# A change to a kernel

A Trainium2 kernel in Tile for eight cores. Each change is traced through the code before it is run; then its result is given, and at the end why.

## The inputs

From the reference program:

~~~python
kernel_name = 'mk_adj_resnorm_d1_adj_r2_3157d2'
~~~

The reference program's inputs, by name, type and shape, before any split over the cores:

~~~text
x: bfloat16 [64, 128, 512]
adj: bfloat16 [64, 128, 128]
L0_gnn_n2e_q_w: bfloat16 [512, 512]
L0_gnn_n2e_q_b: bfloat16 [512]
L0_gnn_n2e_k_w: bfloat16 [512, 512]
L0_gnn_n2e_k_b: bfloat16 [512]
L0_gnn_n2e_v_w: bfloat16 [512, 512]
L0_gnn_n2e_v_b: bfloat16 [512]
L0_gnn_e2n_q_w: bfloat16 [512, 512]
L0_gnn_e2n_q_b: bfloat16 [512]
L0_gnn_e2n_k_w: bfloat16 [512, 512]
L0_gnn_e2n_k_b: bfloat16 [512]
L0_gnn_e2n_v_w: bfloat16 [512, 512]
L0_gnn_e2n_v_b: bfloat16 [512]
L0_gnn_norm1_g: bfloat16 [512]
L0_gnn_norm1_b: bfloat16 [512]
L0_gnn_norm2_g: bfloat16 [512]
L0_gnn_norm2_b: bfloat16 [512]
L0_gnn_norm3_g: bfloat16 [512]
L0_gnn_norm3_b: bfloat16 [512]
L0_gnn_ffn_w1: bfloat16 [2048, 512]
L0_gnn_ffn_b1: bfloat16 [2048]
L0_gnn_ffn_w2: bfloat16 [512, 2048]
L0_gnn_ffn_b2: bfloat16 [512]
~~~

## The kernel

This version passes the check below.

~~~python
from contextlib import ExitStack
from concourse import mybir
from concourse.libnrt import (
    TRN2_NUM_CORES_PER_NODE as NODE,
    PhysicalAddress,
    get_dma_mask_from_physical,
    logical_to_physical_core_id,
)
from concourse.masks import make_identity
BF = mybir.dt.bfloat16
F32 = mybir.dt.float32
ALU = mybir.AluOpType
ACT = mybir.ActivationFunctionType
NG = 8
PG = 2
NP = NG // PG
P = 128
T = PG * P
D = 512
H = 8
MASK = -1.0e30
EPS = 1e-5
PRE = "L0_gnn_"
def input_shard_spec():
    spec = {
        "x": (("core_a", "core_b", "hbm"), None, None),
        "adj": (("core_a", "core_b", "hbm"), None, None),
    }
    for w in ("n2e_v_w", "e2n_q_w", "e2n_k_w", "e2n_v_w", "ffn_w1", "ffn_w2"):
        spec[PRE + w] = (("core_a", "core_b"), "hbm")
    return spec
def bc_mid(ap, n):
    return ap.unsqueeze(1).to_broadcast([ap.shape[0], n, ap.shape[1]])
def route(logical, src_rank, dst_rank, node_id_4):
    base = logical - logical % 8
    me = logical_to_physical_core_id(base + src_rank, node_id_4)
    peer = logical_to_physical_core_id(base + dst_rank, node_id_4)
    pa = PhysicalAddress.from_phys(peer)
    return pa.pnc, pa.rid, get_dma_mask_from_physical(me, peer)
def arms_count():
    every = [[route(k, k % 8, 0, par) for k in range(NODE) if k % 8] for par in (0, 1)]
    return NODE if every[0] == every[1] else 4 * NODE
BIAS = {'av': 1, 'st': 1, 'q1': 0, 'nt': -1, 's0': -20, 'eT': 0, 'z': -3, 'rs': -10, 'v2': 0, 'nfT': 0, 'f1': 1, 'xtb': -20, 'y': 5, 'o': 3, 'b': 1, 'hT': -5, 'rc': -1, 'nf': -20, 'xT': -20, 'nfb': -5, 'f2': 0, 'pr': 3, 'n': 10, 'm0': 1, 'mv': -5, 'xs': 0, 'k1': -5, 'q2': -5, 'v1': -1, 'k2': 0, 'r': -3, 'pt': 1, 'pts': 0, 'm1': 1}
def kind_of(t):
    k = t.writes[0] if t.writes else None
    if isinstance(k, tuple):
        if isinstance(k[0], tuple):
            return "b" if k[1] == "b" else k[1]
        return k[2] if len(k) == 3 and isinstance(k[2], str) else k[0]
    return None
class Task:
    __slots__ = ("costs", "fn", "reads", "writes", "prio", "dma", "stage", "deps", "start", "end", "eng", "left", "users", "table", "ready")
class Plan:
    HOP = 0.12
    def __init__(self, pools, reserve):
        self.free = {k: list(v) for k, v in pools.items()}
        self.reserve = reserve
        self.tasks, self.writers, self.need, self.nuse, self.where = [], {}, {}, {}, {}
        self.readers = {}
    def buf(self, key, pool, n=1):
        self.need[key] = (pool, n)
        self.nuse[key] = 0
        return key
    def add(self, costs, fn, r=(), w=(), prio=0, dma=None, after=(), table=None, ready=0.0):
        t = Task()
        t.costs, t.fn, t.reads, t.writes, t.dma, t.table, t.ready = costs, fn, tuple(r), tuple(w), dma, table, ready
        t.stage = prio
        t.prio = (prio + BIAS.get(kind_of(t), 0), len(self.tasks))
        t.deps = set(after)
        for k in t.reads:
            t.deps.update(self.writers.get(k, ()))
        for k in t.writes:
            if k in t.reads:
                t.deps.update(self.readers.get(k, ()))
        t.deps.discard(t)
        for k in t.reads:
            self.readers.setdefault(k, []).append(t)
        for k in t.writes:
            self.writers.setdefault(k, []).append(t)
        for k in set(t.reads) | set(t.writes):
            if k in self.nuse:
                self.nuse[k] += 1
        t.start = t.end = t.eng = None
        self.tasks.append(t)
        return t
    def simulate(self):
        import heapq
        pending = sorted(self.tasks, key=lambda t: t.prio)
        users = {}
        for t in self.tasks:
            t.left = len(t.deps)
            for d in t.deps:
                users.setdefault(d, []).append(t)
        at = {t: t.ready for t in self.tasks}
        ready = [t for t in pending if t.left == 0]
        busy, order = {}, []
        dma_free, table, queues = 0.0, "exp", {}
        now, wake, release = 0.0, [0.0], []
        alloc = set()
        nuse = dict(self.nuse)
        done = 0
        stages = sorted({t.stage for t in self.tasks})
        count = {s: 0 for s in stages}
        for t in self.tasks:
            count[t.stage] += 1
        first = 0
        ticks = {}
        TICK, PHASE = 3.413, 1.69
        while done < len(self.tasks):
            if not wake:
                left = [t for t in self.tasks if t.start is None]
                raise RuntimeError(f"stuck: {[(t.prio, t.reads, t.writes) for t in left[:6]]} {[ (k, len(v)) for k, v in self.free.items()]}")
            now = heapq.heappop(wake)
            while release and release[0][0] <= now + 1e-9:
                _, _, t = heapq.heappop(release)
                for k in set(t.reads) | set(t.writes):
                    if k in nuse:
                        nuse[k] -= 1
                        if nuse[k] == 0:
                            self.free[self.need[k][0]].extend(self.where[k])
            again = True
            while again:
                again = False
                blocked = set()
                for t in ready:
                    if at[t] > now + 1e-9:
                        continue
                    engs = [(c, e) for e, c in t.costs.items() if busy.get(e, 0.0) <= now + 1e-9]
                    if not engs:
                        continue
                    want = {}
                    for k in t.writes:
                        if k in self.need and k not in alloc:
                            p, n = self.need[k]
                            want[p] = want.get(p, 0) + n
                    spare = {p: self.reserve(p, t.stage, self.stage_now) for p in want}
                    if any(len(self.free[p]) < n + spare[p] or p in blocked for p, n in want.items()):
                        if all(spare[p] == 0 for p in want):
                            blocked.update(want)
                        continue
                    c, e = min(engs)
                    if t.table and t.table != table:
                        c += 1.28
                        table = t.table
                    for k in t.writes:
                        if k in self.need and k not in alloc:
                            p, n = self.need[k]
                            self.where[k] = [self.free[p].pop(0) for _ in range(n)]
                            alloc.add(k)
                    if e == "PE":
                        k = int((now - PHASE) // TICK)
                        hot = ticks.get(k - 1, 0.0) >= 3060
                        rate = (2400 if ticks.get(k - 2, 0.0) < 3060 else 1950) if hot else 1200
                        cols = c * 1950
                        c = cols / rate
                        ticks[k] = ticks.get(k, 0.0) + cols
                    count[t.stage] -= 1
                    t.start, t.eng, t.end = now, e, now + c
                    fin = t.end
                    if t.dma:
                        if len(queues.setdefault(e, [])) >= 8:
                            t.end = max(t.end, queues[e][-8] + c)
                        dma_free = max(dma_free, t.end + t.dma[0]) + t.dma[1]
                        fin = dma_free + 0.9
                        queues[e].append(fin)
                    busy[e] = t.end
                    order.append(t)
                    done += 1
                    heapq.heappush(wake, t.end)
                    heapq.heappush(release, (t.end + self.HOP, len(order), t))
                    heapq.heappush(wake, t.end + self.HOP)
                    ready.remove(t)
                    for u in users.get(t, ()):
                        hop = 0.0 if e == "PE" and "PE" in u.costs else self.HOP
                        at[u] = max(at[u], fin + hop)
                        u.left -= 1
                        if u.left == 0:
                            ready.append(u)
                            heapq.heappush(wake, at[u])
                    ready.sort(key=lambda x: x.prio)
                    again = True
                    break
            while first < len(stages) - 1 and count[stages[first]] == 0:
                first += 1
            self.stage_now = stages[first]
        self.total = max(t.end for t in order)
        return order
    stage_now = 0
TABLES = [("A1", 5), ("A1", 7), ("A1", 6), ("A1", 0), ("A1", 2), ("A1", 3), ("A2", 2), ("A1", 1), ("A2", 1), ("A2", 0), ("A2", 3), ("A1", 4), ("A2", 6), ("F", 0), ("F", 1), ("A2", 7), ("A2", 4), ("A2", 5), ("F", 2), ("F", 3), ("F", 6), ("F", 7), ("F", 4), ("F", 5)]
def gates(exps, gelus):
    prev, cur, kind = [], [], None
    for name, n in TABLES:
        if (name == "F") != kind:
            prev, cur, kind = cur, [], name == "F"
        new = [t for (q, f), t in gelus.items() if 2 * q + f // 4 == n] if kind else [t for (w, g, par, h2), t in exps.items() if (w, g) == (name, n)]
        for t in new:
            t.deps.update(prev)
        cur = cur + new
def to_rank0(tc, cc, sems, first, srcs, recvs, slot, outs):
    nc = tc.nc
    for arm in tc.SwitchCoreId([mybir.EngineType.Pool, mybir.EngineType.SP], n=arms_count()):
        rank = arm.logical % 8
        logical = arm.logical % NODE
        if rank:
            pid, rid, mask = route(logical, rank, 0, arm.node_id_4)
            for sem, src, recv in zip(sems, srcs, recvs):
                cc.remote_dma(slot(recv, rank - 1), src, remote_sem=cc.sems[sem], pid=pid, routing_id=rid, dma_engine_mask=mask)
        else:
            if first:
                cc.wait_entry_barrier(synchronizes=[recvs[0]])
            total = sum(route(logical, r, 0, arm.node_id_4)[2].bit_count() for r in range(1, 8))
            for src, (own, rest) in zip(srcs, outs):
                nc.sync.dma_start(own, src)
            for sem, recv, (own, rest) in zip(sems, recvs, outs):
                cc.wait_inc(cc.sems[sem], total, acquire=[recv])
                nc.sync.dma_start(rest, recv)
STAGE = {("L1", 0): 4, ("L1", 3): 10, ("A1", 0): 20, ("L1", 2): 28, ("L2", 0): 31, ("A1", 3): 34, ("A1", 2): 39, ("L1", 1): 40, ("A1", 1): 41, ("L2", 1): 42, ("A2", 0): 52, ("A2", 1): 56, ("F", 0): 57, ("L2", 3): 58, ("L2", 2): 61, ("A2", 3): 65, ("F", 1): 71, ("A2", 2): 76, ("F", 3): 86, ("F", 2): 96}
ORDER = list(STAGE)
NSLOT = 46
EXP_HEADS = 4
def kernel(tc, ins, outs):
    nc = tc.nc
    out = outs[0]
    I = {k[len(PRE):]: v for k, v in ins.items() if k.startswith(PRE)}
    x_d, adj_d = ins["x"], ins["adj"]
    groups = [list(range(8))]
    lastp = [n // 2 for kind, n in TABLES if kind == "F"][-1]
    last2 = [lastp * PG + gl for gl in range(PG)]
    last_a2 = [n // PG for kind, n in TABLES if kind == "A2"][-1]
    te, ve, se, ge = nc.tensor, nc.vector, nc.scalar, nc.gpsimd
    es = ExitStack()
    es2 = ExitStack()
    const = es.enter_context(tc.tile_pool(name="const", bufs=1))
    psp = es.enter_context(tc.psum_pool(name="psp", bufs=1))
    banks = [psp.tile([P, 512], F32, name=f"bank{i}") for i in range(8)]
    slots = [const.tile([P, 1024], BF, name=f"slot{i}") for i in range(NSLOT)]
    ident = const.tile([P, P], BF, name="ident")
    neghalf = const.tile([P, 1], F32, name="neghalf")
    epscol = const.tile([P, 1], F32, name="epscol")
    sqpre = const.tile([P, 1], F32, name="sqpre")
    xs = const.tile([P, NG, D], BF, name="xs")
    nn = const.tile([P, NG, D], BF, name="nn")
    mb = const.tile([P, NG, P], BF, name="mb")
    mbT = const.tile([P, NG, P], BF, name="mbT")
    wqk = const.tile([P, 8, D], BF, name="wqk")
    wq, wk = wqk[:, 0:4, :], wqk[:, 4:8, :]
    recv = [const.tile([P, 8, 4 * P], BF, name=f"wg{i}") for i in range(2)]
    recv += [const.tile([P, 8, 8 * P], BF, name=f"wg{i}") for i in (2, 3)]
    vecs = const.tile([48, P], BF, name="vecs")
    bcol = const.tile([P, 48], F32, name="bcol")
    bcolb = const.tile([P, 48], BF, name="bcolb")
    rownames = ["n2e_v_b", "e2n_v_b", "norm2_g", "norm2_b", "ffn_b2", "norm3_g", "norm3_b"]
    rows = {v: const.tile([P, D], BF, name="row_" + v) for v in rownames}
    orecv = {g: nc.dram_tensor(f"orecv{g}", [7, P, D], BF) for g in range(NG) if g not in last2}
    orecv[last2[0]], orecv[last2[1]] = recv[0][:, 0:7, :], wqk[:, 0:7, :]
    out_t = out.rearrange("(r g) n d -> g n r d", g=NG)
    out_v = out.rearrange("(r g) n d -> g r n d", g=NG)
    vrow = {}
    vlist = ["n2e_q_b", "n2e_k_b", "e2n_q_b", "e2n_k_b", "norm1_g", "norm1_b", "norm2_g", "norm2_b"]
    for i, v in enumerate(vlist):
        vrow[v] = 4 * i
    def reserve(pool, stage, now):
        ahead = stage - now
        if pool == "S":
            return 0 if ahead < 20 else (8 if ahead < 40 else 12)
        return 0 if ahead < 10 else (2 if ahead < 20 else 3)
    plan = Plan({"S": slots, "B": banks}, reserve)
    where = plan.where
    def S(key, i=0):
        return where[key][i]
    def bank(key, i=0):
        return where[key][i]
    def f32(t):
        return t[:].bitcast(F32)
    def b16(t):
        return t[:].bitcast(BF)
    def add(costs, fn, **kw):
        return plan.add(costs, fn, **kw)
    def eng_copy(e, o, i):
        if e == "ACT":
            se.copy(o, i)
        else:
            ve.tensor_copy(o, i)
    st = 0
    def dma(o, i, lat, w, prio=0):
        add({"SP": 0.37}, lambda e: nc.sync.dma_start(o(), i), w=w, prio=prio, dma=(0.8, lat))
    def ident_fn(e):
        make_identity(nc, ident[:])
        ge.memset(neghalf[:], -0.5)
        ge.memset(epscol[:], EPS)
    add({"Pool": 2.2}, ident_fn, w=["ident"], prio=0)
    def xload(a, b, prio):
        dma(lambda: xs[:, a:b, :], x_d[a:b].rearrange("g n d -> n g d"), 0.39 * (b - a), [("xs", g) for g in range(a, b)], prio=prio)
    for k in ("natq", "natk"):
        plan.buf(k, "S", 2)
    plan.buf("adjs", "S")
    for k in ("nat4", "nat1", "nat2"):
        plan.buf(k, "S")
    wq_v = I["n2e_q_w"].rearrange("(h a p) d -> h p a d", h=2, p=P)
    wk_v = I["n2e_k_w"].rearrange("(h a p) d -> h p a d", h=2, p=P)
    def v3(t, a):
        return t[:].rearrange("p (a d) -> p a d", a=a)
    wn4 = ["n2e_v_w", "e2n_q_w", "e2n_k_w", "e2n_v_w"]
    xload(0, 1, 0)
    xload(1, 2, 0)
    dma(lambda: v3(S("natq", 0), 2), wq_v[0], 0.8, ["natq0", "natq"])
    dma(lambda: v3(S("natq", 1), 2), wq_v[1], 0.8, ["natq1", "natq"])
    for i, v in enumerate(vlist[:2]):
        dma(lambda i=i: vecs[4 * i:4 * i + 4, :], I[v].rearrange("(c p) -> c p", p=P), 0.01, ["vecs0"])
    dma(lambda: v3(S("natk", 0), 2), wk_v[0], 0.8, ["natk0", "natk"])
    for i in range(2):
        dma(lambda i=i: S("nat4")[:, i * 256:(i + 1) * 256], I[wn4[i]][:, :], 0.2, ["nat4a", "nat4"])
    dma(lambda: v3(S("natk", 1), 2), wk_v[1], 0.8, ["natk1", "natk"])
    dma(lambda: v3(S("adjs"), 8), adj_d.rearrange("g i j -> i g j"), 1.46, ["adjs"])
    xload(2, 4, 0)
    def load_row(v, prio, ready):
        add({"Pool": 0.6}, lambda e: ge.dma_start(rows[v][:], I[v][:].unsqueeze(0).to_broadcast([P, D])), w=["row_" + v], prio=prio, dma=(1.3, 0.4), ready=ready)
    load_row("n2e_v_b", 1, 6.0)
    for i in range(2, 4):
        dma(lambda i=i: S("nat4")[:, i * 256:(i + 1) * 256], I[wn4[i]][:, :], 0.2, ["nat4b", "nat4"])
    xload(4, 8, 0)
    for i, v in list(enumerate(vlist))[2:]:
        dma(lambda i=i: vecs[4 * i:4 * i + 4, :], I[v].rearrange("(c p) -> c p", p=P), 0.01, ["vecs"])
    dma(lambda: vecs[32:48, :], I["ffn_b1"].rearrange("(c p) -> c p", p=P), 0.02, ["vecs"])
    dma(lambda: v3(S("nat1"), 4), I["ffn_w1"].rearrange("(i p) c -> p i c", p=P), 0.8, ["nat1"])
    dma(lambda: S("nat2")[:], I["ffn_w2"][:, :], 0.8, ["nat2"])
    def tr8(srcs, dst, r, w, prio, key, split=False):
        n = len(srcs)
        plan.buf(key, "B")
        def pe(e):
            t = b16(bank(key))
            for i, s in enumerate(srcs):
                te.transpose(t[:, i * P:(i + 1) * P], s(), ident[:])
        add({"PE": 0.07 * n}, pe, r=list(r) + ["ident"], w=[key], prio=prio)
        add({"DVE": 0.6 if n == 8 else 0.33, "ACT": 0.9 if n == 8 else 0.48},
            lambda e: eng_copy(e, dst(), b16(bank(key))[:, 0:n * P].rearrange("p (c a k) -> p c a k", k=P, a=2) if split else
                               b16(bank(key))[:, 0:n * P].rearrange("p (a k) -> p a k", k=P)), r=[key], w=w, prio=prio)
    def x_transpose(p, prio):
        plan.buf(("xT", p), "S")
        for gl in range(PG):
            g = p * PG + gl
            tr8([lambda g=g, c=c: xs[:, g, c * P:(c + 1) * P] for c in range(4)],
                lambda p=p, gl=gl: v3(S(("xT", p)), 4)[:, :, gl * P:(gl + 1) * P], [("xs", g)], [("xT", p)], prio, ("xtb", g))
    def w_full(nat, dst, name, h, prio):
        tr8([lambda a=a, c=c: v3(S(nat, h), 2)[:, a, c * P:(c + 1) * P] for c in range(4) for a in range(2)],
            lambda: dst[:, :, h * 256:(h + 1) * 256].rearrange("p c (a k) -> p c a k", k=P), [f"{nat}{h}", nat], [f"{name}{h}"], prio, (name, "b", h), split=True)
    send = ["send0", "send1", "send2", "send3"]
    for s in send:
        plan.buf(s, "S")
    cc = [None]
    def gather(i, prio):
        def fn(e):
            inc = cc[0].remote_dma_broadcast_einops(recv[i][:], S(send[i])[:, 0:recv[i].shape[2]], remote_sem=cc[0].sems[i], repeat="R p f -> S p R f")
            cc[0].wait_inc(cc[0].sems[i], inc, acquire=[recv[i][:]])
        add({"Pool": 0.3}, fn, r=[send[i]], w=[f"wg{i}"], prio=prio, dma=(1.5, 2.9 if i < 2 else 5.8))
    plan.buf("warmb", "B")
    plan.buf("zero", "S")
    add({"DVE": 0.35}, lambda e: ve.memset(S("zero")[:, 0:512], 0.0), w=["zero"], prio=-5)
    def warm(e):
        for _ in range(6):
            te.matmul(bank("warmb")[:], S("zero")[:, 0:P], S("zero")[:, 0:512], start=True, stop=True)
    add({"PE": 1.58}, warm, r=["zero"], w=["warmb"], prio=-5)
    x_transpose(0, 0)
    w_full("natq", wq, "wq", 0, 0)
    w_full("natq", wq, "wq", 1, 1)
    w_full("natk", wk, "wk", 0, 1)
    w_full("natk", wk, "wk", 1, 2)
    tr8([lambda w=w, j=j: S("nat4")[:, w * 256 + j * P:w * 256 + (j + 1) * P] for w in (0, 1) for j in range(2)],
        lambda: v3(S("send0"), 8)[:, 0:4, :], ["nat4a"], ["send0"], -1, "s0b")
    gather(0, -1)
    tr8([lambda w=w, j=j: S("nat4")[:, w * 256 + j * P:w * 256 + (j + 1) * P] for w in (2, 3) for j in range(2)],
        lambda: v3(S("send1"), 8)[:, 0:4, :], ["nat4b"], ["send1"], 21, "s1b")
    gather(1, 21)
    tr8([lambda i=i, j=j: v3(S("nat1"), 4)[:, i, j * P:(j + 1) * P] for i in range(4) for j in range(2)],
        lambda: v3(S("send2"), 8), ["nat1"], ["send2"], 41, "s2b")
    gather(2, 41)
    tr8([lambda j=j: S("nat2")[:, j * P:(j + 1) * P] for j in range(8)],
        lambda: v3(S("send3"), 8), ["nat2"], ["send3"], 42, "s3b")
    gather(3, 42)
    for k in ("nat4a", "nat4b"):
        for t in plan.readers[k]:
            t.reads += ("nat4",)
            plan.nuse["nat4"] += 1
    def bcol_part(lo, hi, key, name, prio):
        plan.buf(("bt", lo), "B")
        add({"PE": 0.07}, lambda e: te.transpose(b16(bank(("bt", lo)))[:, 0:48], vecs[:], ident[0:48, 0:48]) if lo else
            te.transpose(b16(bank(("bt", lo)))[:, 0:8], vecs[0:8, :], ident[0:8, 0:8]), r=[key, "ident"], w=[("bt", lo)], prio=prio)
        def cp(e):
            ve.tensor_copy(bcol[:, lo:hi], b16(bank(("bt", lo)))[:, lo:hi])
            if lo:
                ve.tensor_copy(bcolb[:], b16(bank(("bt", lo)))[:, 0:48])
        add({"DVE": 0.2 if lo else 0.08}, cp, r=[("bt", lo)], w=[name], prio=prio)
    bcol_part(0, 8, "vecs0", "bcol0", 0)
    bcol_part(8, 48, "vecs", "bcol", 22)
    def mask_T(hf):
        key = ("mt", hf)
        plan.buf(key, "B")
        sl = slice(hf * 4, hf * 4 + 4)
        def pe(e):
            for g in range(4):
                te.transpose(b16(bank(key))[:, g * P:(g + 1) * P], v3(S("adjs"), 8)[:, hf * 4 + g, :], ident[:])
        add({"PE": 0.28}, pe, r=["adjs", "ident"], w=[key], prio=6)
        add({"DVE": 0.34}, lambda e: ve.tensor_scalar(mbT[:, sl, :], b16(bank(key))[:, 0:512].rearrange("p (a k) -> p a k", k=P), 0.0, MASK, ALU.is_le, ALU.mult),
            r=[key], w=[("mbT", hf)], prio=6)
    mask_T(0)
    mask_T(1)
    add({"Pool": 3.6}, lambda e: ge.tensor_scalar(mb[:], v3(S("adjs"), 8), 0.0, MASK, ALU.is_le, ALU.mult), r=["adjs"], w=["mb"], prio=25, ready=22.0)
    for i in (1, 2, 3):
        if i > 1:
            x_transpose(i, STAGE["L1", i] - 8)
        else:
            x_transpose(i, 8)
    for i, v in enumerate(rownames[1:]):
        load_row(v, 26, 18.0 + 2 * i)
    def wblk(w):
        return recv[(w - 1) // 2], ((w - 1) % 2) * 2
    def wT(w, c, a):
        if w == 0:
            return wq[:, c, a * P:(a + 1) * P]
        if w == -1:
            return wk[:, c, a * P:(a + 1) * P]
        r, o = wblk(w)
        blk = o + c % 2
        return r[:, 2 * a + c // 2, blk * P:(blk + 1) * P]
    def wTrow(w, c):
        r, o = wblk(w)
        blk = o + c % 2
        return r[:, c // 2::2, blk * P:(blk + 1) * P]
    def w1T(c, f):
        blk = (f % 4) * 2 + c % 2
        return recv[2][:, 2 * (f // 4) + c // 2, blk * P:(blk + 1) * P]
    def w2Trow(f):
        return recv[3][:, f // 8::2, (f % 8) * P:(f % 8 + 1) * P]
    WK = {0: "wq", -1: "wk", 1: "wg0", 2: "wg0", 3: "wg1s", 4: "wg1s"}
    plan.buf("fk", "B")
    plan.buf("fv", "B")
    plan.buf("betab", "S")
    kb0, g10, b10 = vrow["e2n_k_b"], vrow["norm1_g"], vrow["norm1_b"]
    def fold_k(e):
        for a in range(4):
            for c in range(4):
                te.matmul(bank("fk")[:, a:a + 1], wT(3, c, a), bcolb[:, b10 + c:b10 + c + 1], start=(c == 0), stop=(c == 3), skip_group_check=True)
    def fold_v(e):
        for c in range(4):
            te.matmul(bank("fv")[:].rearrange("p (a k) -> p a k", a=4), v3(S("betab"), 8)[:, c, :], wTrow(4, c), start=(c == 0), stop=(c == 3))
    def scale_w(e, c):
        w = recv[1][:, c // 2::2, :].rearrange("p s (w j k) -> p s w j k", w=2, j=2)[:, :, :, c % 2, :]
        ge.tensor_scalar(w, w, bcol[:, g10 + c:g10 + c + 1], None, ALU.mult)
    add({"Pool": 1.1}, lambda e: ge.tensor_copy(v3(S("betab"), 8)[:, 0:4, :], bcolb[:, b10:b10 + 4].unsqueeze(2).to_broadcast([P, 4, P])), r=["bcol"], w=["betab"], prio=30)
    tk = add({"PE": 0.38}, fold_k, r=["wg1", "bcol"], w=["fk"], prio=40)
    tv = add({"PE": 1.055}, fold_v, r=["wg1", "betab"], w=["fv"], prio=40)
    add({"DVE": 0.13}, lambda e: ve.tensor_tensor(bcol[:, kb0:kb0 + 4], bank("fk")[:, 0:4], bcol[:, kb0:kb0 + 4], ALU.add), r=["fk", "bcol"], w=["bcolk"], prio=40)
    add({"DVE": 0.605}, lambda e: ve.tensor_tensor(rows["e2n_v_b"][:], bank("fv")[:], rows["e2n_v_b"][:], ALU.add), r=["fv", "row_e2n_v_b"], w=["row2"], prio=40)
    for c in range(4):
        add({"Pool": 2.2}, lambda e, c=c: scale_w(e, c), r=["wg1", "bcol"], w=["wg1s"], prio=41, after=[tk, tv])
    def lin_T(w, bname, src, key, prio):
        b0 = vrow[bname]
        bk = "bcol0" if b0 < 8 else ("bcolk" if w == 3 else "bcol")
        plan.buf(key, "S")
        for a2 in range(2):
            pk = (key, "b", a2)
            plan.buf(pk, "B")
            def pe(e, a2=a2, pk=pk):
                pt = bank(pk)[:].rearrange("p (a t) -> p a t", a=2)
                for a1 in range(2):
                    a = a2 * 2 + a1
                    for c in range(4):
                        te.matmul(pt[:, a1, :], wT(w, c, a), v3(S(src), 4)[:, c, :], start=(c == 0), stop=(c == 3), skip_group_check=True)
            def ev(e, a2=a2, pk=pk):
                pt = bank(pk)[:].rearrange("p (a t) -> p a t", a=2)
                dst = v3(S(key), 4)
                for a1 in range(2):
                    a = a2 * 2 + a1
                    bias = bcol[:, b0 + a:b0 + a + 1]
                    if e == "ACT":
                        se.activation(dst[:, a, :], pt[:, a1, :], ACT.Identity, bias=bias)
                    else:
                        ve.tensor_scalar(dst[:, a, :], pt[:, a1, :], bias, None, ALU.add)
            add({"PE": 1.055}, pe, r=[src, WK[w] + (str(a2) if w <= 0 else "")], w=[pk], prio=prio)
            add({"ACT": 0.72, "DVE": 0.8}, ev, r=[pk, bk], w=[key], prio=prio)
    def lin_V(w, brow, src, key, prio):
        plan.buf(key, "S")
        for gl in range(PG):
            pk = (key, "b", gl)
            plan.buf(pk, "B")
            def pe(e, gl=gl, pk=pk):
                for c in range(4):
                    te.matmul(bank(pk)[:].rearrange("p (a k) -> p a k", a=4), v3(S(src), 4)[:, c, gl * P:(gl + 1) * P], wTrow(w, c), start=(c == 0), stop=(c == 3))
            add({"PE": 1.055}, pe, r=[src, WK[w]], w=[pk], prio=prio)
            add({"DVE": 0.605}, lambda e, gl=gl, pk=pk: ve.tensor_tensor(v3(S(key), 2)[:, gl, :], bank(pk)[:], rows[brow][:], ALU.add),
                r=[pk, "row2" if w == 4 else "row_" + brow], w=[key], prio=prio)
    def rstd_act(sm, key, prio):
        add({"ACT": 0.2}, lambda e: se.activation(sm[:, 8:9], sm[:, 7:8], ACT.Sqrt, bias=epscol[:]), r=[(key, "mv"), "sqrt"], w=[(key, "vv")], prio=prio, table="sqrt")
        add({"DVE": 0.07}, lambda e: ve.reciprocal(sm[:, 9:10], sm[:, 8:9]), r=[(key, "vv")], w=[(key, "rs")], prio=prio)
    def stats_tail(src, sk, sm, key, prio):
        add({"DVE": 0.6}, lambda e: ve.bn_stats(sm[:, 0:6], src()), r=[sk], w=[(key, "st")], prio=prio)
        add({"DVE": 0.075}, lambda e: ve.bn_aggr(sm[:, 6:8], sm[:, 0:6]), r=[(key, "st")], w=[(key, "mv")], prio=prio)
        rstd_act(sm, key, prio)
    def stats(src, sk, sm, key, prio):
        box = {}
        def g(e):
            ge.tensor_scalar(sm[:, 8:9], sm[:, 7:8], EPS, None, ALU.add)
            ge.tensor_tensor(sm[:, 9:10], sm[:, 8:9], neghalf[:], ALU.pow)
            if box.get("user") and box["user"].eng == "ACT":
                ge.tensor_scalar(sm[:, 10:11], sm[:, 6:7], sm[:, 9:10], -1.0, ALU.mult, ALU.mult)
        add({"DVE": 0.6}, lambda e: ve.bn_stats(sm[:, 0:6], src()), r=[sk], w=[(key, "st")], prio=prio)
        add({"DVE": 0.075}, lambda e: ve.bn_aggr(sm[:, 6:8], sm[:, 0:6]), r=[(key, "st")], w=[(key, "mv")], prio=prio)
        add({"Pool": 0.85}, g, r=[(key, "mv"), "ident"], w=[(key, "rs")], prio=prio)
        return box
    def normalize(e, o, i, sm):
        if e == "ACT":
            se.activation(o, i, ACT.Identity, bias=sm[:, 10:11], scale=sm[:, 9:10])
        else:
            ve.tensor_scalar(o, i, sm[:, 6:7], sm[:, 9:10], ALU.subtract, ALU.mult)
    exps = {}
    gelus = {}
    def attn(which, p, gl, q, k, v, mask, mk, dkey, prio):
        g = p * PG + gl
        tsl = slice(gl * P, (gl + 1) * P)
        K = lambda n: (which, g, n)
        sm = const.tile([P, 36], F32, name=f"sm_{which}_{g}")
        for par in range(2):
            plan.buf(K(f"s{par}"), "B")
            plan.buf(K(f"m{par}"), "S")
        plan.buf(K("pr"), "S")
        plan.buf(K("pt"), "B")
        plan.buf(K("pts"), "S")
        plan.buf(K("av"), "B")
        plan.buf(K("r"), "S")
        def f_s(e):
            kT, qT = v3(S(k), 4), v3(S(q), 4)
            for hh in range(4):
                for par in range(2):
                    sl = slice(par * 64, par * 64 + 64)
                    te.matmul(bank(K(f"s{par}"))[:, hh * P:(hh + 1) * P], qT[sl, hh, tsl], kT[sl, hh, tsl], start=True, stop=True, skip_group_check=True)
        add({"PE": 0.40}, f_s, r=[q, k], w=[K("s0"), K("s1")], prio=prio)
        for par in range(2):
            for h2 in range(0, 4, EXP_HEADS):
                hs = range(h2, h2 + EXP_HEADS)
                def f_m(e, par=par, hs=hs):
                    m = f32(S(K(f"m{par}")))
                    s = bank(K(f"s{par}"))
                    for hh in hs:
                        i = 2 * hh + par
                        ve.tensor_tensor_reduce(m[:, hh * P:(hh + 1) * P], s[:, hh * P:(hh + 1) * P], mask[:, g, :], -0.125, 3.0e38, ALU.add, ALU.min, sm[:, 12 + i:13 + i])
                def f_e(e, par=par, hs=hs):
                    m = f32(S(K(f"m{par}")))
                    pr = v3(S(K("pr")), 8)
                    for hh in hs:
                        i = 2 * hh + par
                        se.activation(pr[:, i, :], m[:, hh * P:(hh + 1) * P], ACT.Exp, bias=sm[:, 12 + i:13 + i], scale=-1.0, accum_out=sm[:, 20 + i:21 + i])
                add({"DVE": 0.21 * EXP_HEADS}, f_m, r=[K(f"s{par}"), mk], w=[K(f"m{par}"), K(f"mm{par}{h2}")], prio=prio)
                exps[which, g, par, h2] = add({"ACT": 0.386 * EXP_HEADS}, f_e, r=[K(f"mm{par}{h2}")], w=[K("pr"), K(f"e{par}")], prio=prio, table="exp")
            for h2 in range(0, 4, EXP_HEADS):
                t = exps[which, g, par, h2]
                t.reads += (K(f"m{par}"),)
                plan.nuse[K(f"m{par}")] += 1
        for par in range(2):
            def f_t(e, par=par):
                pr = v3(S(K("pr")), 8)
                t = b16(bank(K("pt")))
                for hh in range(4):
                    i = 2 * hh + par
                    te.transpose(t[:, i * P:(i + 1) * P], pr[:, i, :], ident[:])
            add({"PE": 0.27}, f_t, r=[K(f"e{par}")], w=[K("pt")], prio=prio)
        for t in plan.writers[K("pt")]:
            t.reads += (K("pr"),)
            plan.nuse[K("pr")] += 1
        add({"DVE": 0.6, "ACT": 0.9}, lambda e: eng_copy(e, S(K("pts"))[:], b16(bank(K("pt")))), r=[K("pt")], w=[K("pts")], prio=prio)
        add({"DVE": 0.1}, lambda e: ve.reciprocal(sm[:, 28:36], sm[:, 20:28]), r=[K("e0"), K("e1")], w=[K("rc")], prio=prio)
        def f_av(e):
            for i in range(8):
                te.matmul(bank(K("av"))[:, i * 64:(i + 1) * 64], v3(S(K("pts")), 8)[:, i, :], v3(S(v), 2)[:, gl, i * 64:(i + 1) * 64], start=True, stop=True, skip_group_check=True)
        add({"PE": 0.28}, f_av, r=[K("pts"), v], w=[K("av")], prio=prio)
        add({"DVE": 0.61}, lambda e: ve.tensor_tensor(f32(S(K("r"))).rearrange("p (h d) -> p h d", h=8), bank(K("av"))[:].rearrange("p (h d) -> p h d", h=8),
                                                      sm[:, 28:36].unsqueeze(2).to_broadcast([P, 8, 64]), ALU.mult),
            r=[K("av"), K("rc")], w=[K("r")], prio=prio)
        def f_x(e):
            (ge if e == "Pool" else ve).tensor_tensor(f32(S(K("r"))), f32(S(K("r"))), xs[:, g, :], ALU.add)
        add({"Pool": 1.11}, f_x, r=[K("r"), ("xs", g)], w=[K("r")], prio=prio)
        box = stats(lambda: f32(S(K("r"))), K("r"), sm, K("ln"), prio)
        if which == "A1":
            plan.buf(K("n"), "S")
            ndst = lambda: S(K("n"))[:, 0:D]
        else:
            ndst = lambda: nn[:, g, :]
        box["user"] = add({"DVE": 0.46, "ACT": 0.8}, lambda e: normalize(e, ndst(), f32(S(K("r"))), sm), r=[K("r"), (K("ln"), "rs")], w=[K("n")], prio=prio)
        plan.buf(K("nt"), "B")
        def f_nt(e):
            for c in range(4):
                te.transpose(b16(bank(K("nt")))[:, c * P:(c + 1) * P], ndst()[:, c * P:(c + 1) * P], ident[:])
        if which == "A1":
            nkey, ev = K("n"), None
        elif p != last_a2:
            nkey, ev = K("nf"), None
            add({"Pool": 2.22}, lambda e: (ge.tensor_tensor(nn[:, g, :], nn[:, g, :], rows["norm2_g"][:], ALU.mult),
                                           ge.tensor_tensor(nn[:, g, :], nn[:, g, :], rows["norm2_b"][:], ALU.add)),
                r=[K("n"), "row_norm2_b", "row_norm2_g"], w=[K("nf")], prio=prio)
        else:
            nkey, ev = K("n"), 1
        g0, b0 = vrow["norm2_g"], vrow["norm2_b"]
        def f_ev(e):
            dst = v3(S(dkey), 4)
            for c in range(4):
                i = b16(bank(K("nt")))[:, c * P:(c + 1) * P]
                if e == "ACT":
                    se.activation(dst[:, c, tsl], i, ACT.Identity, bias=bcol[:, b0 + c:b0 + c + 1], scale=bcol[:, g0 + c:g0 + c + 1])
                else:
                    ve.tensor_scalar(dst[:, c, tsl], i, bcol[:, g0 + c:g0 + c + 1], bcol[:, b0 + c:b0 + c + 1], ALU.mult, ALU.add)
        add({"PE": 0.27}, f_nt, r=[nkey, "ident"], w=[K("nt")], prio=prio)
        if ev:
            add({"DVE": 1.0, "ACT": 1.15}, f_ev, r=[K("nt"), "bcol"], w=[dkey], prio=prio)
            add({"Pool": 2.22}, lambda e: (ge.tensor_tensor(nn[:, g, :], nn[:, g, :], rows["norm2_g"][:], ALU.mult),
                                           ge.tensor_tensor(nn[:, g, :], nn[:, g, :], rows["norm2_b"][:], ALU.add)),
                r=[K("n"), "row_norm2_b", "row_norm2_g"], w=[K("n"), K("nf")], prio=prio + 8)
        else:
            add({"DVE": 0.33, "ACT": 0.48}, lambda e: eng_copy(e, v3(S(dkey), 4)[:, :, tsl], b16(bank(K("nt")))[:, 0:D].rearrange("p (c k) -> p c k", c=4)),
                r=[K("nt")], w=[dkey], prio=prio)
    oc, sqt = [None], [None]
    def ffn_out(g, K, sm, pr, z, tail=False):
        sm2 = const.tile([P, 36], F32, name=f"sm_G_{g}")
        add({"DVE": 0.67}, lambda e: ve.scalar_tensor_tensor(z(), z(), sm[:, 9:10], xs[:, g, :], ALU.mult, ALU.add),
            r=[K("y"), K("t1"), (K("l3"), "rs"), ("xs", g)], w=[K("y"), K("z")], prio=pr)
        if tail:
            stats_tail(z, K("z"), sm2, K("l4"), pr)
            box = {}
        else:
            box = stats(z, K("z"), sm2, K("l4"), pr)
        halves = [slice(0, D // 2), slice(D // 2, D)] if g == last2[1] else [slice(0, D)]
        box["user"] = add({"DVE": 0.46} if tail else {"DVE": 0.46, "ACT": 0.8}, lambda e: [normalize(e, nn[:, g, c], z()[:, c], sm2) for c in halves], r=[K("y"), (K("l4"), "rs")], w=[K("o")], prio=pr)
        def f_send(e):
            first = oc[0] is None
            if first:
                es2.close()
                oc[0] = es.enter_context(tc.collective(replica_groups=groups, shared_outs=[o if i in last2 else o[:] for i, o in orecv.items()], sems=NG + 1))
            o = orecv[g]
            if g not in last2:
                to_rank0(tc, oc[0], [g], first, [nn[:, g, :]], [o[:]], lambda v, r: v[r], [(out_v[g][0], out_v[g][1:8])])
            elif g == last2[0]:
                to_rank0(tc, oc[0], [g], False, [nn[:, g, :]], [o], lambda v, r: v[:, r, :], [(out_t[g][:, 0, :], out_t[g][:, 1:8, :])])
            else:
                cs = [slice(i * D // 2, (i + 1) * D // 2) for i in range(2)]
                to_rank0(tc, oc[0], [g, NG], False, [nn[:, g, c] for c in cs], [o[:, :, c] for c in cs], lambda v, r: v[:, r, :],
                         [(out_t[g][:, 0, c], out_t[g][:, 1:8, c]) for c in cs])
        add({"Pool": 0.9}, f_send, r=[K("o"), "wg0", "wg1", "wg2", "wg3"], w=[("sent", g)], prio=pr + 2)
    def ffn_last(p, g, gl, K, sm, pr):
        st = const.tile([P, 24], F32, name=f"sm_last{g}")
        plan.buf(K("f3"), "B")
        CH = [("f2", 0, 3), ("f3", 3, 4)]
        for b, a0, a1 in CH:
            def pe(e, b=b, a0=a0, a1=a1):
                o = bank(K(b))[:, 0:(a1 - a0) * P]
                te.matmul(o, ident[:], nn[:, g, a0 * P:a1 * P], start=True, stop=False, skip_group_check=True)
                for f in range(16):
                    te.matmul(o.rearrange("p (a k) -> p a k", k=P), v3(S(("hT", p, f // 4)), 4)[:, f % 4, gl * P:(gl + 1) * P], w2Trow(f)[:, a0:a1, :],
                              start=False, stop=(f == 15), skip_group_check=True)
            add({"PE": 1.12 * (a1 - a0)}, pe, r=[("hT", p, f4) for f4 in range(4)] + ["wg3", "ident", ("A2", g, "nfb")], w=[K(b)], prio=pr)
            for a in range(a0, a1):
                add({"DVE": 0.2}, lambda e, a=a, a0=a0, b=b: ve.bn_stats(st[:, 6 * a:6 * a + 6], bank(K(b))[:, (a - a0) * P:(a - a0 + 1) * P]), r=[K(b)], w=[K("st")], prio=pr)
        add({"DVE": 0.1}, lambda e: ve.bn_aggr(sm[:, 6:8], st[:]), r=[K("st")], w=[(K("l3"), "mv")], prio=pr)
        rstd_act(sm, K("l3"), pr)
        def t1(e):
            z = f32(S(K("y")))
            for b, a0, a1 in CH:
                ve.scalar_tensor_tensor(z[:, a0 * P:a1 * P], bank(K(b))[:, 0:(a1 - a0) * P], sm[:, 6:7], rows["norm3_g"][:, a0 * P:a1 * P], ALU.subtract, ALU.mult)
        add({"DVE": 0.78}, t1, r=[K("f2"), K("f3"), (K("l3"), "mv"), "row_norm3_g"], w=[K("y"), K("t1")], prio=pr)
        ffn_out(g, K, sm, pr, lambda: f32(S(K("y"))), True)
    def ffn(p, prio):
        for f4 in range(4):
            plan.buf(("hT", p, f4), "S")
        for f2 in range(8):
            pk = ("f1", p, f2)
            plan.buf(pk, "B")
            def pe(e, f2=f2, pk=pk):
                pt = bank(pk)[:].rearrange("p (a t) -> p a t", a=2)
                for f1 in range(2):
                    for c in range(4):
                        te.matmul(pt[:, f1, :], w1T(c, f2 * 2 + f1), v3(S(("nfT", p)), 4)[:, c, :], start=(c == 0), stop=(c == 3), skip_group_check=True)
            def ge_(e, f2=f2, pk=pk):
                pt = bank(pk)[:].rearrange("p (a t) -> p a t", a=2)
                for f1 in range(2):
                    f = f2 * 2 + f1
                    se.activation(v3(S(("hT", p, f // 4)), 4)[:, f % 4, :], pt[:, f1, :], ACT.Gelu, bias=bcol[:, 32 + f:33 + f])
            add({"PE": 1.055}, pe, r=[("nfT", p), "wg2"], w=[pk], prio=prio)
            gelus[p, f2] = add({"ACT": 0.72}, ge_, r=[pk, "bcol"], w=[("hT", p, f2 // 2)], prio=prio, table="gelu")
        for gl in range(PG):
            g = p * PG + gl
            K = lambda n, g=g: ("F", g, n)
            sm = const.tile([P, 36], F32, name=f"sm_F_{g}")
            add({"Pool": 1.11}, lambda e, g=g: ge.tensor_tensor(nn[:, g, :], nn[:, g, :], rows["ffn_b2"][:], ALU.add),
                r=[("A2", g, "nf"), "row_ffn_b2"] + ([] if p == last_a2 else [("A2", g, "nt")]), w=[("A2", g, "nfb")], prio=prio)
            add({"Pool": 1.11}, lambda e, g=g: ge.tensor_tensor(xs[:, g, :], xs[:, g, :], rows["norm3_b"][:], ALU.add),
                r=[("xs", g), "row_norm3_b", ("A2", g, "n")], w=[("xs", g)], prio=prio)
            plan.buf(K("f2"), "B")
            plan.buf(K("y"), "S")
            if g in last2:
                if gl == 0:
                    sqt[0] = add({"ACT": 0.2}, lambda e: se.activation(sqpre[:], epscol[:], ACT.Sqrt), r=["ident"], w=["sqrt"], prio=prio, table="sqrt", after=[t for t in gelus.values()])
                if gl == PG - 1:
                    ffn_last(p, g, gl, K, sm, prio + 1)
                    continue
            for f4 in range(4):
                def pe2(e, f4=f4, gl=gl, K=K):
                    for fi in range(4):
                        f = f4 * 4 + fi
                        te.matmul(bank(K("f2"))[:].rearrange("p (a k) -> p a k", a=4), v3(S(("hT", p, f4)), 4)[:, fi, gl * P:(gl + 1) * P], w2Trow(f), start=(f == 0), stop=(f == 15))
                add({"PE": 1.055}, pe2, r=[("hT", p, f4), "wg3"] + ([K("f2")] if f4 else []), w=[K("f2")], prio=prio + 1)
            pr = prio + 1
            y = lambda K=K: f32(S(K("y")))
            add({"DVE": 0.605}, lambda e, g=g, y=y, K=K: ve.tensor_tensor(y(), bank(K("f2"))[:], nn[:, g, :], ALU.add), r=[K("f2"), ("A2", g, "nfb")], w=[K("y")], prio=pr)
            if g in last2:
                stats_tail(y, K("y"), sm, K("l3"), pr)
            else:
                stats(y, K("y"), sm, K("l3"), pr)
            add({"DVE": 0.67}, lambda e, y=y, sm=sm: ve.scalar_tensor_tensor(y(), y(), sm[:, 6:7], rows["norm3_g"][:], ALU.subtract, ALU.mult),
                r=[K("y"), (K("l3"), "mv"), "row_norm3_g"], w=[K("y"), K("t1")], prio=pr)
            ffn_out(g, K, sm, pr, y, g in last2)
    for kind, p in ORDER:
        prio = STAGE[kind, p]
        if kind == "L1":
            lin_T(0, "n2e_q_b", ("xT", p), ("q1", p), prio)
            lin_T(-1, "n2e_k_b", ("xT", p), ("k1", p), prio)
            lin_V(1, "n2e_v_b", ("xT", p), ("v1", p), prio + 1)
        elif kind == "A1":
            plan.buf(("eT", p), "S")
            for gl in range(PG):
                attn("A1", p, gl, ("q1", p), ("k1", p), ("v1", p), mbT, ("mbT", p // 2), ("eT", p), prio + gl)
        elif kind == "L2":
            lin_T(2, "e2n_q_b", ("xT", p), ("q2", p), prio)
            lin_T(3, "e2n_k_b", ("eT", p), ("k2", p), prio)
            lin_V(4, "e2n_v_b", ("eT", p), ("v2", p), prio + 1)
        elif kind == "A2":
            plan.buf(("nfT", p), "S")
            for gl in range(PG):
                attn("A2", p, gl, ("q2", p), ("k2", p), ("v2", p), mb, "mb", ("nfT", p), prio + gl)
        else:
            ffn(p, prio)
    gates(exps, gelus)
    sqt[0].deps.update(gelus.values())
    order = plan.simulate()
    with es:
        cc[0] = es2.enter_context(tc.collective(replica_groups=groups, shared_outs=[r[:] for r in recv], sems=4))
        with tc.manual_schedule(engines={mybir.EngineType.PE, mybir.EngineType.Activation, mybir.EngineType.DVE, mybir.EngineType.Pool, mybir.EngineType.SP}):
            for t in order:
                t.fn(t.eng)
~~~

## The check

Each version is built for the chip and then run in the instruction-level simulator with its race detector on. The run must end, and the outputs must be finite and agree with the reference within bounds. A version can fail by a data race, a semaphore race, a deadlock, NaN or inf, wrong values, a read of memory that it has not written, or a refusal by the build. The simulator fills memory that was never written with NaN and refuses most reads of bytes that still belong to an earlier tile. Tile gives a tile its slot at its first write; tiles of one tag take their slots in the order in which the code first writes them, while other ready work may be reordered; a deadlock over slots is found when the kernel is built.

## Change 1, to the kernel above

~~~diff
--- before.py
+++ after.py
@@ -28,6 +28,8 @@
     }
     for w in ("n2e_v_w", "e2n_q_w", "e2n_k_w", "e2n_v_w", "ffn_w1", "ffn_w2"):
         spec[PRE + w] = (("core_a", "core_b"), "hbm")
+    for v in ("norm1_g", "norm1_b"):
+        spec[PRE + v] = ("hbm",)
     return spec
 def bc_mid(ap, n):
     return ap.unsqueeze(1).to_broadcast([ap.shape[0], n, ap.shape[1]])
@@ -244,11 +246,12 @@
     mbT = const.tile([P, NG, P], BF, name="mbT")
     wqk = const.tile([P, 8, D], BF, name="wqk")
     wq, wk = wqk[:, 0:4, :], wqk[:, 4:8, :]
-    recv = [const.tile([P, 8, 4 * P], BF, name=f"wg{i}") for i in range(2)]
+    recv = [const.tile([P, 8, 4 * P + 4 * i], BF, name=f"wg{i}") for i in range(2)]
     recv += [const.tile([P, 8, 8 * P], BF, name=f"wg{i}") for i in (2, 3)]
-    vecs = const.tile([48, P], BF, name="vecs")
-    bcol = const.tile([P, 48], F32, name="bcol")
-    bcolb = const.tile([P, 48], BF, name="bcolb")
+    vecs = const.tile([42, P], BF, name="vecs")
+    bcol = const.tile([P, 42], F32, name="bcol")
+    fsum = const.tile([P, 8], F32, name="fsum")
+    betar = const.tile([P, 2 * P], BF, name="betar")
     rownames = ["n2e_v_b", "e2n_v_b", "norm2_g", "norm2_b", "ffn_b2", "norm3_g", "norm3_b"]
     rows = {v: const.tile([P, D], BF, name="row_" + v) for v in rownames}
     orecv = {g: nc.dram_tensor(f"orecv{g}", [7, P, D], BF) for g in range(NG) if g not in last2}
@@ -256,7 +259,7 @@
     out_t = out.rearrange("(r g) n d -> g n r d", g=NG)
     out_v = out.rearrange("(r g) n d -> g r n d", g=NG)
     vrow = {}
-    vlist = ["n2e_q_b", "n2e_k_b", "e2n_q_b", "e2n_k_b", "norm1_g", "norm1_b", "norm2_g", "norm2_b"]
+    vlist = ["n2e_q_b", "n2e_k_b", "e2n_q_b", "e2n_k_b", "norm2_g", "norm2_b"]
     for i, v in enumerate(vlist):
         vrow[v] = 4 * i
     def reserve(pool, stage, now):
@@ -321,7 +324,9 @@
     xload(4, 8, 0)
     for i, v in list(enumerate(vlist))[2:]:
         dma(lambda i=i: vecs[4 * i:4 * i + 4, :], I[v].rearrange("(c p) -> c p", p=P), 0.01, ["vecs"])
-    dma(lambda: vecs[32:48, :], I["ffn_b1"].rearrange("(c p) -> c p", p=P), 0.02, ["vecs"])
+    dma(lambda: vecs[24:40, :], I["ffn_b1"].rearrange("(c p) -> c p", p=P), 0.02, ["vecs"])
+    dma(lambda: vecs[40:42, :], I["norm1_g"].rearrange("(c p) -> c p", p=P), 0.01, ["vecs"])
+    add({"Pool": 0.6}, lambda e: ge.dma_start(betar[:], I["norm1_b"][:].unsqueeze(0).to_broadcast([P, 2 * P])), w=["betar"], prio=2, dma=(1.3, 0.2), ready=9.0)
     dma(lambda: v3(S("nat1"), 4), I["ffn_w1"].rearrange("(i p) c -> p i c", p=P), 0.8, ["nat1"])
     dma(lambda: S("nat2")[:], I["ffn_w2"][:, :], 0.8, ["nat2"])
     def tr8(srcs, dst, r, w, prio, key, split=False):
@@ -368,8 +373,38 @@
     tr8([lambda w=w, j=j: S("nat4")[:, w * 256 + j * P:w * 256 + (j + 1) * P] for w in (0, 1) for j in range(2)],
         lambda: v3(S("send0"), 8)[:, 0:4, :], ["nat4a"], ["send0"], -1, "s0b")
     gather(0, -1)
-    tr8([lambda w=w, j=j: S("nat4")[:, w * 256 + j * P:w * 256 + (j + 1) * P] for w in (2, 3) for j in range(2)],
-        lambda: v3(S("send1"), 8)[:, 0:4, :], ["nat4b"], ["send1"], 21, "s1b")
+    def bcol_part(lo, hi, key, name, prio):
+        plan.buf(("bt", lo), "B")
+        add({"PE": 0.07}, lambda e: te.transpose(b16(bank(("bt", lo)))[:, 0:42], vecs[:], ident[0:42, 0:42]) if lo else
+            te.transpose(b16(bank(("bt", lo)))[:, 0:8], vecs[0:8, :], ident[0:8, 0:8]), r=[key, "ident"], w=[("bt", lo)], prio=prio)
+        def cp(e):
+            ve.tensor_copy(bcol[:, lo:hi], b16(bank(("bt", lo)))[:, lo:hi])
+        add({"DVE": 0.12 if lo else 0.08}, cp, r=[("bt", lo)], w=[name], prio=prio)
+    bcol_part(0, 8, "vecs0", "bcol0", 0)
+    bcol_part(8, 42, "vecs", "bcol", 20)
+    plan.buf("s1b", "B")
+    def s1_pe(e):
+        t = b16(bank("s1b"))
+        for i, (w, j) in enumerate([(2, 0), (3, 0), (2, 1), (3, 1)]):
+            te.transpose(t[:, i * P:(i + 1) * P], S("nat4")[:, w * 256 + j * P:w * 256 + (j + 1) * P], ident[:])
+    def s1_ev(e):
+        dst = S("send1")[:, 0:512].rearrange("p (w j k) -> p w j k", w=2, j=2)
+        for j in range(2):
+            i = b16(bank("s1b"))[:, j * 256:(j + 1) * 256].rearrange("p (w k) -> p w k", w=2)
+            if e == "ACT":
+                se.activation(dst[:, :, j, :], i, ACT.Copy, scale=bcol[:, 40 + j:41 + j])
+            else:
+                ve.tensor_scalar(dst[:, :, j, :], i, bcol[:, 40 + j:41 + j], None, ALU.mult)
+    def s1_beta(e):
+        acc, hi, lo = fsum[:, 0:2], S("send1")[:, 512:514], S("send1")[:, 514:516]
+        for i in range(2):
+            ve.tensor_tensor_reduce(S("betaj")[:, 0:256], S("nat4")[:, (2 + i) * 256:(3 + i) * 256], betar[:], 1.0, 0.0, ALU.mult, ALU.add, acc[:, i:i + 1])
+        ve.tensor_copy(hi, acc)
+        ve.tensor_tensor(lo, acc, hi, ALU.subtract)
+    plan.buf("betaj", "S")
+    add({"PE": 0.28}, s1_pe, r=["nat4b", "ident"], w=["s1b"], prio=21)
+    add({"DVE": 0.46, "ACT": 0.75}, s1_ev, r=["s1b", "bcol"], w=["send1"], prio=21)
+    add({"DVE": 0.85}, s1_beta, r=["nat4b", "betar"], w=["betaj", "send1"], prio=21)
     gather(1, 21)
     tr8([lambda i=i, j=j: v3(S("nat1"), 4)[:, i, j * P:(j + 1) * P] for i in range(4) for j in range(2)],
         lambda: v3(S("send2"), 8), ["nat1"], ["send2"], 41, "s2b")
@@ -381,17 +416,6 @@
         for t in plan.readers[k]:
             t.reads += ("nat4",)
             plan.nuse["nat4"] += 1
-    def bcol_part(lo, hi, key, name, prio):
-        plan.buf(("bt", lo), "B")
-        add({"PE": 0.07}, lambda e: te.transpose(b16(bank(("bt", lo)))[:, 0:48], vecs[:], ident[0:48, 0:48]) if lo else
-            te.transpose(b16(bank(("bt", lo)))[:, 0:8], vecs[0:8, :], ident[0:8, 0:8]), r=[key, "ident"], w=[("bt", lo)], prio=prio)
-        def cp(e):
-            ve.tensor_copy(bcol[:, lo:hi], b16(bank(("bt", lo)))[:, lo:hi])
-            if lo:
-                ve.tensor_copy(bcolb[:], b16(bank(("bt", lo)))[:, 0:48])
-        add({"DVE": 0.2 if lo else 0.08}, cp, r=[("bt", lo)], w=[name], prio=prio)
-    bcol_part(0, 8, "vecs0", "bcol0", 0)
-    bcol_part(8, 48, "vecs", "bcol", 22)
     def mask_T(hf):
         key = ("mt", hf)
         plan.buf(key, "B")
@@ -431,28 +455,24 @@
         return recv[2][:, 2 * (f // 4) + c // 2, blk * P:(blk + 1) * P]
     def w2Trow(f):
         return recv[3][:, f // 8::2, (f % 8) * P:(f % 8 + 1) * P]
-    WK = {0: "wq", -1: "wk", 1: "wg0", 2: "wg0", 3: "wg1s", 4: "wg1s"}
-    plan.buf("fk", "B")
+    WK = {0: "wq", -1: "wk", 1: "wg0", 2: "wg0", 3: "wg1", 4: "wg1"}
     plan.buf("fv", "B")
     plan.buf("betab", "S")
-    kb0, g10, b10 = vrow["e2n_k_b"], vrow["norm1_g"], vrow["norm1_b"]
-    def fold_k(e):
+    kb0 = vrow["e2n_k_b"]
+    def fold_sum(e):
+        part = recv[1][:, :, 512:516].rearrange("p (a h) (o w) -> p o h a w", h=2, o=2)
+        total = fsum[:].rearrange("p (a w) -> p a w", w=2)
+        ge.tensor_tensor(total, part[:, 0, 0], part[:, 0, 1], ALU.add)
+        for h in range(2):
+            ge.tensor_tensor(total, total, part[:, 1, h], ALU.add)
+        ge.tensor_tensor(bcol[:, kb0:kb0 + 4], bcol[:, kb0:kb0 + 4], total[:, :, 0], ALU.add)
+    def fold_v(e):
         for a in range(4):
-            for c in range(4):
-                te.matmul(bank("fk")[:, a:a + 1], wT(3, c, a), bcolb[:, b10 + c:b10 + c + 1], start=(c == 0), stop=(c == 3), skip_group_check=True)
-    def fold_v(e):
-        for c in range(4):
-            te.matmul(bank("fv")[:].rearrange("p (a k) -> p a k", a=4), v3(S("betab"), 8)[:, c, :], wTrow(4, c), start=(c == 0), stop=(c == 3))
-    def scale_w(e, c):
-        w = recv[1][:, c // 2::2, :].rearrange("p s (w j k) -> p s w j k", w=2, j=2)[:, :, :, c % 2, :]
-        ge.tensor_scalar(w, w, bcol[:, g10 + c:g10 + c + 1], None, ALU.mult)
-    add({"Pool": 1.1}, lambda e: ge.tensor_copy(v3(S("betab"), 8)[:, 0:4, :], bcolb[:, b10:b10 + 4].unsqueeze(2).to_broadcast([P, 4, P])), r=["bcol"], w=["betab"], prio=30)
-    tk = add({"PE": 0.38}, fold_k, r=["wg1", "bcol"], w=["fk"], prio=40)
-    tv = add({"PE": 1.055}, fold_v, r=["wg1", "betab"], w=["fv"], prio=40)
-    add({"DVE": 0.13}, lambda e: ve.tensor_tensor(bcol[:, kb0:kb0 + 4], bank("fk")[:, 0:4], bcol[:, kb0:kb0 + 4], ALU.add), r=["fk", "bcol"], w=["bcolk"], prio=40)
+            te.matmul(bank("fv")[:, a * P:(a + 1) * P], v3(S("betab"), 8)[:, a, :], ident[:], start=True, stop=True, skip_group_check=True)
+    add({"Pool": 0.6}, fold_sum, r=["wg1", "bcol", "send1"], w=["bcolk", "bv2"], prio=30)
+    add({"Pool": 1.1}, lambda e: ge.tensor_copy(v3(S("betab"), 8)[:, 0:4, :], fsum[:].rearrange("p (a w) -> p a w", w=2)[:, :, 1:2].to_broadcast([P, 4, P])), r=["bv2"], w=["betab"], prio=30)
+    add({"PE": 0.28}, fold_v, r=["betab", "ident"], w=["fv"], prio=40)
     add({"DVE": 0.605}, lambda e: ve.tensor_tensor(rows["e2n_v_b"][:], bank("fv")[:], rows["e2n_v_b"][:], ALU.add), r=["fv", "row_e2n_v_b"], w=["row2"], prio=40)
-    for c in range(4):
-        add({"Pool": 2.2}, lambda e, c=c: scale_w(e, c), r=["wg1", "bcol"], w=["wg1s"], prio=41, after=[tk, tv])
     def lin_T(w, bname, src, key, prio):
         b0 = vrow[bname]
         bk = "bcol0" if b0 < 8 else ("bcolk" if w == 3 else "bcol")
@@ -680,7 +700,7 @@
                 pt = bank(pk)[:].rearrange("p (a t) -> p a t", a=2)
                 for f1 in range(2):
                     f = f2 * 2 + f1
-                    se.activation(v3(S(("hT", p, f // 4)), 4)[:, f % 4, :], pt[:, f1, :], ACT.Gelu, bias=bcol[:, 32 + f:33 + f])
+                    se.activation(v3(S(("hT", p, f // 4)), 4)[:, f % 4, :], pt[:, f1, :], ACT.Gelu, bias=bcol[:, 24 + f:25 + f])
             add({"PE": 1.055}, pe, r=[("nfT", p), "wg2"], w=[pk], prio=prio)
             gelus[p, f2] = add({"ACT": 0.72}, ge_, r=[pk, "bcol"], w=[("hT", p, f2 // 2)], prio=prio, table="gelu")
         for gl in range(PG):
~~~

### Trace

1. Hunks in order.
- `input_shard_spec`: `norm1_g` and `norm1_b` become sharded over `hbm`, 256 of 512 elements per core.
- Tiles: `recv[1]` grows to [128, 8, 516]; `vecs` and `bcol` shrink to 42; `bcolb` goes; `fsum` [P, 8] F32 and `betar` [P, 256] BF are added.
- `vlist` loses the norm1 vectors.
- Loads: `ffn_b1` to rows 24:40, gamma to rows 40:42, `betar` by a Pool DMA.
- `bcol_part` moves up; `s1_pe`, `s1_ev` and `s1_beta` replace the second `tr8`; new plan buffer `betaj`.
- The old `bcol_part` is removed.
- The fold: `fold_k`, `scale_w` and bank `fk` go; `fold_sum` and a new `fold_v` come; `WK` 3 and 4 read `wg1`.
- The Gelu bias column base moves from 32 to 24.

2. Row bookkeeping. `vrow` gives q 0, k 4, e2n_q 8, e2n_k 12, norm2_g 16, norm2_b 20; the vectors end at 24. `vecs[24:40, :]` is 16 rows of `ffn_b1`, and Gelu reads `bcol[:, 24 + f:25 + f]` for f = 0..15, columns 24..39. Gamma holds 256 elements, so `(c p)` with p=128 gives two rows, 40 and 41. All 42 rows are written. The transpose uses `ident[0:42, 0:42]` and writes 42 bf16 columns, an even count starting at an aligned word, which meets the Trainium skill's PSUM page on 2-byte transposes. The copy `bcol[:, 8:42]` matches. No remaining line names `bcolb`, `fk`, `wg1s` or `vrow["norm1_g"]`.

3. Does the local gamma half match the local weight columns? The weights are `(("core_a", "core_b"), "hbm")`: 128 output rows and 256 input columns, the columns cut by `hbm`. Gamma is cut by the same axis. `wT` reads slot `2 * a + c // 2`, block `o + c % 2`, so input block c = 2h + j with h the hbm half. Local column `40 + j` is gamma for block 2h + j. It matches.

4. Block order in `s1_pe`: t[0:128] is (w2, j0), t[128:256] (w3, j0), t[256:384] (w2, j1), t[384:512] (w3, j1). `s1_ev` for j=0 takes columns 0:256 as (w, k) into `dst[:, :, 0, :]`, that is send columns 0:128 and 256:384. For j=1, bank columns 256:512 go to 128:256 and 384:512. Final blocks are K j0, K j1, V j0, V j1. `wblk(3)` has o=0 and `wblk(4)` has o=2, so readers agree. Partitions after the transpose are input dims, so the [P, 1] scale is gamma per input dim.

5. Operands of `s1_ev`. The DVE form has one PSUM bf16 input, an F32 [P, 1] scalar and an SBUF output. The ACT form is `ACT.Copy` with `scale=bcol[...]`; the Trainium skill lets an ACTIVATE take a per-partition scale pointer and puts copy in every table set, so no `table` is needed. Its scale is written under `bcol`, which the task reads.

6. Is the beta sum right? In `f_m` the call forms (s + mask) times -0.125, then min from 3.0e38 into the last operand. The new call forms (nat4 * betar) * 1.0 and adds from 0.0. Partitions are output rows; `(2 + i) * 256` selects `e2n_k_w` and `e2n_v_w`. It uses unscaled weights, as W times beta needs, since `s1_ev` does not write `nat4`. The accumulator is F32; only the discarded `betaj` is bf16. Both tensor inputs are in SBUF from partition 0, so the two-quadrant hazard does not arise.

7. Hi and lo: `hi` is acc in bf16 at 512:514, `lo` is acc minus hi at 514:516. Each column pair is (K, V). acc is read on DVE after the reduce wrote it; the skill says a same-engine read after write needs a wait, and Tile generates it from the overlapping `fsum` accesses.

8. Who writes all 516 columns before the gather? Columns 0:512 come from `s1_ev`, 512:516 from `s1_beta`, both `w` on `send1`; `gather(1)` reads `send1` and so depends on both. The source slice is `0:recv[i].shape[2]` = 0:516 within a 1024-wide slot. The destination [P, 8, 516] has eight slots of 516, agreeing with `"R p f -> S p R f"`. The wait increment is returned by the broadcast call, so no constant goes stale.

9. Can the `nat4` slot be released too early? The loop over `plan.readers["nat4b"]` runs after both `s1_pe` and `s1_beta` are registered, adding `nat4` to each and counting it. The slot stays until both end. `betaj` has one use and is freed after it. `send1` stays until `fold_sum`, the last reader. These are a few slots out of 46; the reserve of 8 or 12 applies only to stages at least 20 ahead. `fk` frees a bank. The graph s1 → gather → fold_sum → betab → fold_v → row2 has no cycle.

10. `fold_sum` indices. `part` is p, o, h, a, w from slot 2a + h and column 512 + 2o + w. `part[:, 0, 0] + part[:, 0, 1]` adds the hi parts of both halves; the loop adds lo for h = 0 and 1. `total` is [P, 4, 2], equal to fsum's eight columns. Then `bcol[:, 12:16]` gains `total[:, :, 0]`; column 12 + a, partition p is output a*128 + p, which `lin_T` uses after `bcolk`. All operands are SBUF, so Pool is legal. Each core stays in its own partitions, so the Q7 warning about other cores' partitions does not bite.

11. Does `fold_sum` overwrite `fsum[:, 0:2]` while `s1_beta` still reads it? It reads `send1`, hence follows `s1_beta` in issue, and Tile tracks the write after read on `fsum`.

12. `fold_v`: `betab[p, a, k]` = total[p, a, 1] for every k. With `ident` moving, out[k, n] = total[n, a, 1], the V bias of output a*128 + n in every row. Four matmuls fill disjoint 128-column ranges of one bank, each complete in itself. Their repeated `start=True` clears only bits, and nothing accumulates afterwards. Rounding the sum to bf16 is of the size of the bf16 row it is added to.

13. Do consumers still wait? K and V matmuls read `wg1`, now already scaled. K evacuation reads `bcolk`; V evacuation reads `row2`. The PE reads of `recv[1]` follow the `acquire=[recv[i][:]]`. The removed `after=[tk, tv]` guarded an in-place scaling that no longer exists. `eT` is the normalized value without gamma, and only K and V of L2 read it; q2 reads `xT`, with unscaled `n` weights in `wg0`.

14. Does the stride 516 disturb later aliases? `orecv` borrows `recv[0]` and `wqk`, not `recv[1]`. Slots begin at multiples of 1032 bytes, which suits bf16 and keeps 4-byte alignment. Space grows by 64 + 512 + 32 bytes less the shrunken tiles, too little to sum.

15. `betar`: the local 256 elements are broadcast to 128 partitions, same dtype as the other rows, under key `betar` that `s1_beta` reads. Its half matches the local columns as in step 3.

16. No fault was found. The riskiest new access is the read of `recv[1][:, :, 512:516]`: it closes because `s1_beta` declares `w=["betaj", "send1"]` before the gather that fills `wg1`. What remains is the builder's view of the 516-wide broadcast and of the Copy with a pointer scale, and the replanned order. The forecast is a pass.

Verdict before the run: it passes the check (chance of passing: 83 in 100).

### Result

The version passed the check.

## Why change 1 passed

A near version read memory that it had not written, or went out of bounds:

~~~text
concourse.bass_interp.WorkerFailure: Worker process crashed during simulation: 1 (exit code 1), 2 (exit code 1), 3 (exit code 1), 4 (exit code 1), 5 (exit code 1), 6 (exit code 1), 7 (exit code 1), 8 (exit code 1)
Worker 1 raised RuntimeError: Attempt to read data for sbuf tensor bcol_168 (id: 66) accessed memory that's uninitialized
(The other workers' errors are in this exception's `raised`, and on stderr.)
~~~

From that version to this one (the hunks that bear on the fault; 3 others are left out):

~~~diff
--- before.py
+++ after.py
@@ -374,4 +374,13 @@
         lambda: v3(S("send0"), 8)[:, 0:4, :], ["nat4a"], ["send0"], -1, "s0b")
     gather(0, -1)
+    def bcol_part(lo, hi, key, name, prio):
+        plan.buf(("bt", lo), "B")
+        add({"PE": 0.07}, lambda e: te.transpose(b16(bank(("bt", lo)))[:, 0:42], vecs[:], ident[0:42, 0:42]) if lo else
+            te.transpose(b16(bank(("bt", lo)))[:, 0:8], vecs[0:8, :], ident[0:8, 0:8]), r=[key, "ident"], w=[("bt", lo)], prio=prio)
+        def cp(e):
+            ve.tensor_copy(bcol[:, lo:hi], b16(bank(("bt", lo)))[:, lo:hi])
+        add({"DVE": 0.12 if lo else 0.08}, cp, r=[("bt", lo)], w=[name], prio=prio)
+    bcol_part(0, 8, "vecs0", "bcol0", 0)
+    bcol_part(8, 42, "vecs", "bcol", 20)
     plan.buf("s1b", "B")
     def s1_pe(e):
@@ -406,13 +417,4 @@
             t.reads += ("nat4",)
             plan.nuse["nat4"] += 1
-    def bcol_part(lo, hi, key, name, prio):
-        plan.buf(("bt", lo), "B")
-        add({"PE": 0.07}, lambda e: te.transpose(b16(bank(("bt", lo)))[:, 0:42], vecs[:], ident[0:42, 0:42]) if lo else
-            te.transpose(b16(bank(("bt", lo)))[:, 0:8], vecs[0:8, :], ident[0:8, 0:8]), r=[key, "ident"], w=[("bt", lo)], prio=prio)
-        def cp(e):
-            ve.tensor_copy(bcol[:, lo:hi], b16(bank(("bt", lo)))[:, lo:hi])
-        add({"DVE": 0.12 if lo else 0.08}, cp, r=[("bt", lo)], w=[name], prio=prio)
-    bcol_part(0, 8, "vecs0", "bcol0", 0)
-    bcol_part(8, 42, "vecs", "bcol", 20)
     def mask_T(hf):
         key = ("mt", hf)
~~~

The riskiest point is who writes `bcol[:, 40 + j:41 + j]` before `s1_ev` reads it. `Plan.add` builds dependencies at call time: `t.deps.update(self.writers.get(k, ()))` sees only writers already registered. In the passing version `bcol_part(8, 42, "vecs", "bcol", 20)` is called before `s1_ev` is added, so `r=["s1b", "bcol"]` finds the copy into columns 8 to 41, and `simulate` must emit that copy first.

The near version declares the same read, but calls `bcol_part` only after `gather(1, 21)` and the later transposes. `self.writers` then has no entry for `"bcol"`, so the declared read adds no dependency. The planner may emit `s1_ev` before the copy, and Tile cannot order a read after a write not yet emitted. The message says just this: `sbuf tensor bcol_168` "accessed memory that's uninitialized". The message names the tensor but not the instruction; in the printed code `s1_ev` is the only task added between the two places of `bcol_part` that reads `bcol`, and every other reader is added after both. The rule comes from the code of `Plan.add`; the refusal of unwritten bytes comes from the message.

Three other hunks of the diff are not printed. The message names only `bcol`, and the effect of those hunks alone is not run.

On a chip. No chip run of this version is shown, and a pass in the simulator leaves that open.

The trace in hindsight. The forecast was right, but the deciding line was not closed. Step 5 says the scale is "written under `bcol`, which the task reads"; that is true yet insufficient, because the key orders anything only if its writer was added earlier. Step 1 noted that `bcol_part` "moves up" and no step tested why. Step 16 named columns 512:516 as the riskiest access; the near run broke on `bcol` instead.

Step 14 is true but leaves its sum undone: "64 + 512 + 32 bytes less the shrunken tiles, too little to sum" names the growth rightly; the saving is 24 bytes of `bcol` and 96 of the removed `bcolb`, and `vecs` keeps 256 bytes per partition, so the net is 488 bytes before any padding. The conclusion stands.

The pass settles the doubts over the 516-wide broadcast and the replanned order; the Copy scale only if ACT was chosen.

To carry over. In a planner that resolves read keys against writers registered so far, check for each added read that the task writing that key is added earlier in the program text, not merely that the key names match.
